# A change to a kernel

A Trainium2 kernel in raw Bass. Each change is traced through the code before it is run; then its result is given, and at the end why.

## The inputs

From the reference program:

~~~python
kernel_name = 'mk_gnn_ffn_d4_gnn_r16_923d71'
~~~

The reference program's inputs, by name, type and shape:

~~~text
x: float32 [625, 512]
src: int32 [10000]
dst: int32 [10000]
edge_attr_128: float32 [10000, 128]
node_vec1: float32 [625, 1]
L0_gnn_eps: float32 []
L0_gnn_W1: float32 [512, 1024]
L0_gnn_b1: float32 [1024]
L0_gnn_g1: float32 [1024]
L0_gnn_be1: float32 [1024]
L0_gnn_W2: float32 [1024, 512]
L0_gnn_b2: float32 [512]
L0_gnn_g2: float32 [512]
L0_gnn_be2: float32 [512]
L0_ffn_router_w: float32 [512, 8]
L0_ffn_w1: float32 [8, 512, 128]
L0_ffn_b1: float32 [8, 128]
L0_ffn_w2: float32 [8, 128, 512]
L0_ffn_b2: float32 [8, 512]
L0_ffn_gamma: float32 [8, 512]
L0_ffn_beta: float32 [8, 512]
L1_gnn_We: float32 [3, 128, 512]
L1_gnn_be: float32 [3, 512]
L1_gnn_eps: float32 [3]
L1_gnn_W1: float32 [3, 512, 512]
L1_gnn_b1: float32 [3, 512]
L1_gnn_W2: float32 [3, 512, 512]
L1_gnn_b2: float32 [3, 512]
L1_gnn_gamma: float32 [3, 512]
L1_gnn_beta: float32 [3, 512]
L1_gnn_Wf: float32 [512, 512]
L1_gnn_bf: float32 [512]
L1_ffn_w_gating: float32 [512, 6]
L1_ffn_gamma: float32 [512]
L1_ffn_w1: float32 [6, 512, 128]
L1_ffn_w2: float32 [6, 128, 512]
L2_gnn_f_w1: float32 [64, 16]
L2_gnn_f_b1: float32 [16]
L2_gnn_f_w2: float32 [16, 16]
L2_gnn_f_b2: float32 [16]
L2_gnn_s1_w: float32 [4, 16, 512]
L2_gnn_s1_b: float32 [4, 512]
L2_gnn_b1_w: float32 [4, 16, 512]
L2_gnn_b1_b: float32 [4, 512]
L2_gnn_wq: float32 [4, 512, 512]
L2_gnn_bq: float32 [4, 512]
L2_gnn_wk: float32 [4, 512, 512]
L2_gnn_bk: float32 [4, 512]
L2_gnn_wv: float32 [4, 512, 512]
L2_gnn_bv: float32 [4, 512]
L2_gnn_wo: float32 [4, 512, 512]
L2_gnn_bo: float32 [4, 512]
L2_gnn_s2_w: float32 [4, 16, 512]
L2_gnn_s2_b: float32 [4, 512]
L2_gnn_b2_w: float32 [4, 16, 512]
L2_gnn_b2_b: float32 [4, 512]
L2_gnn_m_w1: float32 [4, 512, 512]
L2_gnn_m_b1: float32 [4, 512]
L2_gnn_m_w2: float32 [4, 512, 512]
L2_gnn_m_b2: float32 [4, 512]
L2_ffn_router_w: float32 [64, 512]
L2_ffn_bias_corr: float32 [64]
L2_ffn_Wg: float32 [64, 512, 160]
L2_ffn_Wu: float32 [64, 512, 160]
L2_ffn_Wd: float32 [64, 160, 512]
L2_ffn_sWg: float32 [512, 512]
L2_ffn_sWu: float32 [512, 512]
L2_ffn_sWd: float32 [512, 512]
L3_gnn_W1: float32 [512, 512]
L3_gnn_b1: float32 [512]
L3_gnn_W2: float32 [512, 512]
L3_gnn_b2: float32 [512]
L3_ffn_gate_w: float32 [512, 8]
L3_ffn_gate_b: float32 [8]
L3_ffn_w1: float32 [8, 512, 1024]
L3_ffn_b1: float32 [8, 1024]
L3_ffn_w2: float32 [8, 1024, 512]
L3_ffn_b2: float32 [8, 512]
~~~

## The kernel

This version passes the check below. Parts that the changes do not touch are left out, as marked.

~~~python
import concourse.bass as bass
from concourse import mybir
from contextlib import ExitStack
F32 = mybir.dt.float32
BF16 = mybir.dt.bfloat16
F16 = mybir.dt.float16
I32 = mybir.dt.int32
U32 = mybir.dt.uint32
ALU = mybir.AluOpType
ACT = mybir.ActivationFunctionType
AX = mybir.AxisListType
N, E, D = 625, 10000, 512
R = 125
T = N // R
PARTS = ((0, 112), (112, R))
EC = E // R
HF = 313
NP = 2 * HF
KD = D // 128
NSLOT = 84
USED = (E + T * 127) // 128
NOWHERE = 16384
# ... lines 23 to 27 left out
        self.engine, self.sem, self.n = engine, sem, 0
    def mark(self, ins):
        ins.then_inc(self.sem, 1)
        self.n += 1
    def wait(self):
        self.engine.wait_ge(self.sem, self.n)
    def link(self, ins):
        self.mark(ins)
        self.wait()
class Ring:
    def __init__(self, readers, sems, slots):
        self.readers, self.sems, self.slots = readers, sems, slots
# ... lines 40 to 51 left out
def matmul_rows(nc, out, lhs, rhs, nk):
    for k in range(nk):
        last = nc.tensor.matmul(out, lhs(k), rhs(k), start=(k == 0), stop=(k == nk - 1))
    return last
# ... lines 56 to 133 left out
def edges_block(nc, p, b, A):
# ... lines 135 to 141 left out
    G, NG, NB = 10, EC // 10, T
    KR, RG, RR, LG = 6, 4, 3, 4
# ... lines 144 to 147 left out
        at = 8192 + 3968 * (g % 2)
# ... lines 149 to 162 left out
    with nc.Block(no_gpsimd_drain=True) as block:
# ... lines 164 to 252 left out
        def _(dve):
# ... lines 254 to 336 left out
            behind = b.scan_a[0:R, :, :].rearrange("p k j -> p (k j)")[:, 0:NSLOT * NB]\
# ... lines 338 to 423 left out
EARLY = 28
def l0_gnn_block(nc, p, b, A):
# ... lines 426 to 432 left out
    with nc.Block(no_gpsimd_drain=True) as block:
# ... lines 434 to 442 left out
        def _(pool):
            slot = EARLY
# ... lines 445 to 454 left out
        def _(dve):
# ... lines 456 to 475 left out
            rest, rounded = b.V[0:96, 0, :], b.V[0:96, 1, 0:256].bitcast(BF16)
# ... lines 477 to 591 left out
def l0_ffn_block(nc, p, b, A):
# ... lines 593 to 597 left out
    NE, TD = 8, 3
    GA = 3 * R
    TP = T - TD
    TL = 2
# ... lines 602 to 607 left out
    S = [b.H[0:R, :, :], b.V[0:R, :, :], b.P[0:R, :, 0:D]]
    C = b.col_of["f0b1"]
    with nc.Block(no_gpsimd_drain=True) as block:
# ... lines 611 to 710 left out
        def _(pool):
            pool.wait_ge(p.f0_gamma, 32)
            for e in range(NE):
                first = TL if e == NE - 1 else 0
# ... lines 715 to 734 left out
                pe.wait_ge(s["xt_ready"], tiles)
# ... lines 736 to 841 left out
def l1_gnn_block(nc, p, b, A, hb):
# ... lines 843 to 856 left out
    NL, GR, HR, PR, G = 3, 12, 8, 3, 4
    arrived = p.sems(*(f"g1_rows_in{u}" for u in range(GR)))
# ... lines 859 to 873 left out
    NE, NF = 6, 64
# ... lines 875 to 898 left out
    with nc.Block(no_gpsimd_drain=True) as block:
        @block.sync
        def _(sp):
            def row(i, name_at, of):
# ... lines 903 to 952 left out
            for n in range(2):
                sp.wait_ge(s["affine_zero"], n + 1)
                for part in range(2):
                    at = 1024 * n + 512 * part
# ... lines 957 to 992 left out
        def _(pe):
# ... lines 994 to 1001 left out
            def first(layer, m, bank, group, half):
# ... lines 1003 to 1065 left out
            def next_condition(t):
# ... lines 1067 to 1072 left out
                for i in range(2):
                    last = nc.tensor.matmul(b.ps[0:R, COND[t][i], :], b.GT[32 * i:32 * i + 32, t * R:(t + 1) * R],
                                            b.affine[0][32 * i:32 * i + 32, i * D:(i + 1) * D], start=True, stop=True,
                                            tile_position=(32 * i, 0))
# ... lines 1077 to 1586 left out
def l2_gnn_block(nc, p, b, A):
# ... lines 1588 to 1593 left out
    NL, NH = 4, 4
    NJ = NH * T
    Wq, Wk, Wv, Wo, M1, M2 = (b.W[:, 2048 * i:2048 * (i + 1)].rearrange("p (k n) -> p k n", k=KD) for i in range(6))
    P = [b.P[0:R, u, :] for u in range(5)]
# ... lines 1598 to 1604 left out
    QA, TL = (20, 21, 22, 25), (16, 17)
# ... lines 1606 to 1613 left out
    with nc.Block(no_gpsimd_drain=True) as block:
        @block.sync
        def _(sp):
# ... lines 1617 to 1620 left out
            for layer in range(NL - 1):
                sb, rows = A["L2_gnn_sb"][layer + 1], A["L2_gnn_rows"][layer + 1]
# ... lines 1623 to 1647 left out
        def _(pool):
            def add_row(layer, n, t):
                pool.wait_ge(s["y_ready"], norm(layer, n, t))
                at, done = (512, s["bo_added"]) if n == 0 else (1024, s["mb2_added"])
# ... lines 1652 to 1663 left out
        def _(pe):
# ... lines 1665 to 1670 left out
            def cond(layer, n, t):
# ... lines 1672 to 1675 left out
                for a in range(2):
                    last = nc.tensor.matmul(b.ps[0:R, 6 + a, :], b.GT[32 * a:32 * a + 32, t * R:(t + 1) * R],
                                            b.affine[n][32 * a:32 * a + 32, a * D:(a + 1) * D], start=True, stop=True,
                                            tile_position=(32 * a, 0))
# ... lines 1680 to 1692 left out
            def value(layer, t):
# ... lines 1694 to 1831 left out
        def _(act):
# ... lines 1833 to 1866 left out
            def attended_out(layer, j):
# ... lines 1868 to 1871 left out
                nc.scalar.activation(OT[t % 2][:, h, :], b.ps[:, 4, 0:R], ACT.Copy).then_inc(s["ot_out"], 1)
# ... lines 1873 to 1921 left out
        def _(dve):
# ... lines 1923 to 1973 left out
            for layer in range(NL):
# ... lines 1975 to 1977 left out
                for m in range(NH):
                    dve.wait_ge(s["q_mm"], NH * layer + m + 1)
# ... lines 1980 to 1983 left out
                for i in range(NJ):
                    t = i // NH
                    if i < NH:
                        dve.wait_ge(s["qb_mm"], NH * layer + i + 1)
# ... lines 1988 to 2024 left out
                        norm_second(layer + 1, 0, t)
                        norm_third(layer + 1, 0, t)
# ... lines 2027 to 2037 stand in the diff
    sW = [b.W[:, 2048 * i:2048 * (i + 1)].rearrange("p (k n) -> p k n", k=KD) for i in range(3)]
    units = [(m, lo, hi) for m in range(KD) for lo, hi in ((0, 3 * R), (3 * R, N))]
    pf, lf = (x[:, :, :].rearrange("p t n -> p (t n)") for x in (b.P, b.LOGC))
    ht, vf = (x[:, :, :].rearrange("p t n -> p (t n)") for x in (b.HT, b.V))
    TE = T * NE
    def table(at, n=TE):
        return pf[0:R, at:at + n]
    def by_tile(x):
        return x.rearrange("p (t e) -> p t e", t=T)
    picks = table(0, K * TE)
    scores, biased, masked = (by_tile(table(1920 + TE * i)) for i in range(3))
    found, found_int = table(2880, T * K), table(2912, T * K).bitcast(I32)
    in_slot_int, slot_int = (table(2944 + 32 * i, T * K).bitcast(I32) for i in range(2))
    in_slot, slot = (table(3008 + 32 * i, T * K) for i in range(2))
    group_pick = table(2880, TG * T * NG).rearrange("p (k t g) -> p k t g", k=TG, t=T)
    hot = b.RB[0:R, 512:512 + TE]
    prod = ht[0:R, 2560:2560 + K * TE]
    up = [vf[:, 384 * i:384 * (i + 1)] for i in range(2)]
# ... lines 2056 to 2065 stand in the diff
        @block.sync
        def _(sp):
# ... lines 2068 to 2080 stand in the diff
                nc.gpsimd.memset(x, 0.0).then_inc(s["cleared"], 1)
            for j, (m, lo, hi) in enumerate(units):
                pool.wait_ge(s["read"], 2 * (j + 1))
# ... lines 2084 to 2088 left out
            pool.wait_ge(s["cleared"], 6)
            for sl in range(r.GR):
                r.gather(pool, sl)
        @block.tensor
        def _(pe):
# ... lines 2094 to 2100 left out
            def down(t):
                pe.wait_ge(s["hidden"], 7 if t < 2 else 8)
                matmul_rows(nc, b.ps[0:R, DOWN[t], :], lambda k: b.HT[:, k, t * R:(t + 1) * R],
                            lambda k: sW[2][:, k, :], KD).then_inc(s["down_mm"], 1)
# ... lines 2105 to 2118 left out
            for t in range(T - 1):
                nc.tensor.matmul(by_tile(b.ps[0:R, 6, 0:TE])[:, t + 1:T, :], b.ones[0:R, 0:R],
# ... lines 2121 to 2123 left out
            pe.wait_ge(s["slots"], 1)
            nc.tensor.matmul(b.ps[0:NE, 4, 2:3], b.tri[0:NE, 0:NE], slots, start=True, stop=True)\
                .then_inc(s["first_mm"], 1)
            unit(5)
            pe.wait_ge(s["first"], 1)
# ... lines 2129 to 2142 stand in the diff
        def _(act):
            act.wait_ge(s["logits"], 1)
            nc.scalar.activation(scores, by_tile(b.ps[0:R, 7, 0:TE]), ACT.Sigmoid).then_inc(s["scores"], 1)
            for j, (m, lo, hi) in enumerate(units):
                act.wait_ge(s["gate_mm"], j + 1)
                nc.scalar.activation(b.HT[:, m, lo:hi], b.ps[:, 2 * (j % 2), 0:hi - lo], ACT.Silu).then_inc(s["read"], 1)
# ... lines 2149 to 2151 left out
                nc.scalar.activation(up[j % 2][:, 0:hi - lo], b.ps[:, 2 * (j % 2) + 1, 0:hi - lo], ACT.Copy)\
                    .then_inc(s["read"], 1)
        @block.vector
        def _(dve):
# ... lines 2156 to 2158 left out
            group, gh = b.gate_tmp[0:R, :, :], b.gate_hot[0:R, :, :]
# ... lines 2160 to 2194 left out
            for k in range(K):
                c.mark(v.tensor_tensor(by_tile(picks[:, k * TE:(k + 1) * TE]),
                                       b.iota[0:R, 0:NE].unsqueeze(1).to_broadcast(wide),
                                       idxf[0:R, :, k:k + 1].to_broadcast(wide), ALU.is_equal))
            c.wait()
            v.reduce_sum(hot, picks.rearrange("p (k a) -> p a k", k=K), AX.X).then_inc(s["hot"], 1)
# ... lines 2201 to 2203 left out
            c.link(v.reduce_sum(b.few[0:R, 0, 0:T], r.gates.rearrange("p (k t) -> p t k", k=K), AX.X))
            c.link(v.tensor_scalar(b.few[0:R, 0, 0:T], b.few[0:R, 0, 0:T], 1e-20, None, ALU.add))
            c.link(v.reciprocal(b.few[0:R, 1, 0:T], b.few[0:R, 0, 0:T]))
# ... lines 2207 to 2246 stand in the diff
                v.tensor_tensor(b.X[0:R, t, :], b.X[0:R, t, :], b.ps[0:R, DOWN[t], :], ALU.add).then_inc(s["added"], 1)
    close_retired(retired)
class Route:
    def __init__(self, nc, b, A, ne, k, ns, rows):
        self.nc, self.b, self.A = nc, b, A
        self.ne, self.k, self.ns, self.rows = ne, k, ns, rows
    def expert(self, sp, sl):
        return sp.value_load(self.b.slot_expert[0:1, sl:sl + 1], min_val=0, max_val=self.ne - 1)
    def weights(self, name, e):
        return self.A[name][bass.ds(e, 1), :, :].rearrange("a p n -> p (a n)")
    def gather(self, pool, sl):
        self.nc.gpsimd.indirect_dma_start(
            self.in_rows[sl % self.GR], None, self.b.node_rows,
            bass.IndirectOffsetOnAxis(ap=self.b.slot_node[:, sl:sl + 1], axis=0), bounds_check=N - 1,
            oob_is_err=False).then_inc(self.arrived[sl % self.GR], 16)
    def scatter(self, pool, sl, out, done):
        self.nc.gpsimd.indirect_dma_start(
# ... lines 2264 to 2285 stand in the diff
        super().__init__(nc, b, A, *args)
        self.w_first = [b.W[:, 4096 * u:4096 * (u + 1)] for u in range(2)]
# ... lines 2288 to 2290 left out
        self.gates = b.LOGC[:, :, :].rearrange("p t n -> p (t n)")[0:R, 608:608 + T * self.k]
    def load_first(self, sp, sl):
        u = sl % 2
        e = self.expert(sp, sl)
        sp.dma_start(self.w_first[u], self.weights("L3_ffn_w1", e)).then_inc(self.w1_in[u], 16)
        sp.dma_start(self.bias[u], self.weights("L3_ffn_b1", e)).then_inc(self.w1_in[u], 16)
    def load_second(self, sp, sl):
        u = sl % 2
        sp.dma_start(self.w_second[u], self.weights("L3_ffn_w2", self.expert(sp, sl))).then_inc(self.w2_in[u], 16)
# ... lines 2300 to 2306 stand in the diff
                   "d_mm", "y_mm", "copied")
    w_in, arrived, rows = r.w_in, r.arrived, r.in_rows
    scattered = r.scattered = p.sems(*(f"f2_rows_out{u}" for u in range(YR)))
    p.g3_weights, p.g3_rows, p.f3_in = p.sems("g3_weights_in", "g3_rows_in", "f3_in")
    Wgu = [x.rearrange("p (k n) -> p k n", k=KD) for x in r.w_gu]
    ht = b.HT[:, :, :].rearrange("p k n -> p (k n)")
    xT = [ht[:, 512 * i:512 * (i + 1)].rearrange("p (k n) -> p k n", k=KD) for i in range(2)]
    hid = [ht[:, 1024 + HM * i:1024 + HM * (i + 1)] for i in range(4)]
    rest = [ht[:, 1536 + 128 * i:1664 + 128 * i] for i in range(2)]
# ... lines 2316 to 2321 stand in the diff
            sp.dma_start(W1[:, :], A["L3_gnn_W12"][:, 0:2048]).then_inc(p.g3_weights, 16)
            sp.dma_start(W2[:, :], A["L3_gnn_W12"][:, 2048:4096]).then_inc(p.g3_weights, 16)
            sp.dma_start(b.RB[:, 0:1024], A["L3_gnn_b12"].partition_broadcast(128)).then_inc(p.g3_rows, 16)
# ... lines 2325 to 2453 stand in the diff
    NE, K, NS, K2 = r3.ne, r3.k, r3.ns, r2.k
    TE = T * NE
    s = semaphores(p, "g3", "chain", "in0", "in1", "in2", "in3", "in4", "summed", "var", "std", "xn_ready", "t_mm", "xt_ready",
                   "deg_mm", "deg_read", "row_summed", "biased", "agg_mm", "agg_ready", "first_mm", "first_read", "second_mm",
                   "var2", "std2", "yn_ready", "t2_mm", "yt_ready", "logits", "hot", "shifted", "exp", "counted", "slots",
                   "base_mm", "base", "behind", "placed", "expert_mm", "expert", "gates_ready", "gates_mm", "gates_out",
                   "place_hot", "table_mm", "node", "row", "b2_mm", "b2_added", "numbered", "values", "b2_zero")
    tile_in = [s[f"in{t}"] for t in range(T)]
    r3.w1_in, r3.w2_in = p.sems("f3_w1_in0", "f3_w1_in1"), p.sems("f3_w2_in0", "f3_w2_in1")
    r3.arrived = p.sems(*(f"f3_rows_in{u}" for u in range(r3.GR)))
# ... lines 2464 to 2467 left out
    rows = [b.W[0:R, 3072 * t:3072 * (t + 1)].rearrange("p (k d) -> p k d", k=K2) for t in range(T)]
    back = r2.rows[1024:1024 * (K2 + 1), :].rearrange("(k n) d -> n k d", k=K2)
    gate_b, B2 = b.RB[:, 1856:1864], b.RB[:, 1024:1536]
    lf = b.LOGC[:, :, :].rearrange("p t n -> p (t n)")
# ... lines 2472 to 2475 left out
    value, value_int = lf[0:R, 512:512 + T * K], lf[0:R, 544:544 + T * K].bitcast(I32)
    slots, slots_int, slots_sh = lf[0:NE, 1152:1153], lf[0:NE, 1154:1155].bitcast(I32), lf[0:NE, 1156:1157].bitcast(I32)
    base, ends = lf[0:NE, 1158:1159], lf[0:NE, 1160:1161]
    diag, behind = lf[0:NE, 1216:1216 + NE], lf[0:NE, 1280:1280 + NS]
    place_hot = [lf[0:R, 1408 + 128 * i:1536 + 128 * i] for i in range(T * K)]
    slot_value = [lf[0:R, 2688 + 18 * i:2688 + 18 * i + NS] for i in range(T * K)]
    row_float = lf[:, 1312:1312 + NS]
# ... lines 2483 to 2486 left out
    found, in_slot, slot = (lf[0:R, 3040 + 12 * i:3040 + 12 * i + T * K] for i in range(3))
    found_int, in_slot_int, slot_int = (lf[0:R, 3076 + 12 * i:3076 + 12 * i + T * K].bitcast(I32) for i in range(3))
# ... lines 2489 to 2492 left out
    with nc.Block(no_gpsimd_drain=True) as block:
        @block.sync
        def _(sp):
            for u in range(len(r2.scattered)):
                sp.wait_ge(r2.scattered[u], 16 * len(range(u, r2.ns, len(r2.scattered))))
            for t in range(T):
                for lo, hi in PARTS:
                    sp.dma_start(rows[t][lo:hi], back[t * R + lo:t * R + hi, :, :]).then_inc(tile_in[t], 16)
# ... lines 2501 to 2514 left out
            sp.wait_ge(s["expert"], 1)
# ... lines 2516 to 2518 left out
            sp.wait_ge(p.f3_stored, 32 * (T + K))
            sp.wait_ge(s["row"], 1)
        @block.gpsimd
        def _(pool):
            nc.gpsimd.memset(no_rows, 0.0).then_inc(s["b2_zero"], 1)
            nc.gpsimd.memset(B2, 0.0).then_inc(s["b2_zero"], 1)
            nc.gpsimd.iota(value_int, pattern=[[1024, K], [R, T]], base=1024 - NOWHERE, channel_multiplier=1)\
                .then_inc(s["numbered"], 1)
            pool.wait_ge(s["numbered"], 1)
            nc.gpsimd.tensor_copy(value, value_int).then_inc(s["values"], 1)
# ... lines 2529 to 2534 left out
            pool.wait_ge(p.f3_stored, 32 * (T + K))
# ... lines 2536 to 2539 left out
        def _(pe):
            def turned(t):
# ... lines 2542 to 2544 left out
                if t >= 2:
                    pe.wait_ge(s["xt_ready"], t - 1)
# ... lines 2547 to 2573 left out
            for t in range(T):
# ... lines 2575 to 2579 left out
                pe.wait_ge(s["xt_ready"], t + 1)
# ... lines 2581 to 2730 left out
            v.tensor_copy(slots, slots_sh).then_inc(s["slots"], 1)
# ... lines 2732 to 2737 left out
            v.tensor_scalar(diag, b.ident[0:NE, 0:NE], base, 128.0, ALU.mult, ALU.mult).then_inc(s["base"], 1)
            c.link(v.tensor_tensor(ends, base, slots, ALU.add))
            v.tensor_scalar(behind, b.iota[0:NE, 0:NS], ends, None, ALU.is_ge).then_inc(s["behind"], 1)
# ... lines 2741 to 2752 left out
            v.tensor_copy(b.slot_expert[:, 0:NS], b.slot_weight[:, 0:NS]).then_inc(s["expert"], 1)
# ... lines 2754 to 2768 left out
            v.tensor_copy(b.slot_row[:, 0:NS], row_float).then_inc(s["row"], 1)
# ... lines 2770 to 2779 left out
def l3_routed_block(nc, p, b, A, r, out):
    NS, U, GR, YR, H2 = r.ns, 2, r.GR, 4, 2 * D // 128
# ... lines 2782 to 2785 left out
    rows = [b.V[0:R, t, :] for t in range(T)], [b.H[0:R, t, :] for t in range(T)]
    node_hot = b.XT[:, :, :].rearrange("p k n -> p (k n)")[:, 0:N]
    last_rows = b.result[(r.ns - 1) % 4]
    w1_in, w2_in, arrived = r.w1_in, r.w2_in, r.arrived
    scattered = r.scattered = p.sems(*(f"f3_rows_out{u}" for u in range(YR)))
# ... lines 2791 to 2793 left out
    xT = [ht[:, 512 * i:512 * (i + 1)].rearrange("p (k n) -> p k n", k=KD) for i in range(2)]
    hT = [ht[:, 1024 * (i + 1):1024 * (i + 2)].rearrange("p (k n) -> p k n", k=H2) for i in range(2)]
    with nc.Block(no_gpsimd_drain=True) as block:
        @block.sync
        def _(sp):
# ... lines 2799 to 2805 left out
            for t in range(T):
                for k in range(r.k):
                    at = 1024 * (k + 1) + t * R
                    for lo, hi in PARTS:
                        sp.dma_start(rows[k][t][lo:hi], r.rows[at + lo:at + hi, :]).then_inc(tile_in[t], 16)
# ... lines 2811 to 2816 left out
        def _(pool):
            for sl in range(NS - 1):
                pool.wait_ge(s["copied"], sl + 1)
                r.scatter(pool, sl, b.result[sl % YR][:, :], scattered[sl % YR])
                if sl + GR < NS:
                    pool.wait_ge(s["x_mm"], sl + 1)
                    r.gather(pool, sl + GR)
        @block.tensor
        def _(pe):
            def rows_transposed(sl):
                pe.wait_ge(arrived[sl % GR], 16 * (sl // GR + 1))
                if sl:
                    pe.wait_ge(s["xt_ready"], sl)
                for k in range(KD):
                    last = nc.tensor.transpose(b.ps[:, 0, k * 128:(k + 1) * 128],
                                               r.in_rows[sl % GR][:, k * 128:(k + 1) * 128], b.ident[:, :])
                last.then_inc(s["x_mm"], 1)
            rows_transposed(0)
            for sl in range(NS):
                u = sl % U
                pe.wait_ge(s["xt_ready"], sl + 1)
                pe.wait_ge(w1_in[u], 32 * (sl // U + 1))
                for m in range(H2):
                    if sl or m >= 4:
                        pe.wait_ge(s["hidden_ready"], sl * H2 + m - 3)
                    matmul_rows(nc, b.ps[:, 1 + m % 4, 0:128], lambda k: W1[u][:, k, m * 128:(m + 1) * 128],
                                lambda k: xT[u][:, k, :], KD).then_inc(s["hidden_mm"], 1)
# ... lines 2844 to 2847 left out
                if sl >= 2:
                    pe.wait_ge(s["copied"], sl - 1)
                matmul_rows(nc, b.ps[:, 6 + u, :], lambda k: hT[u][:, k, :], lambda k: W2[u][:, k, :], H2)\
                    .then_inc(s["y_mm"], 1)
            pe.wait_ge(s["summed"], 1)
            pe.wait_ge(s["hidden_ready"], NS * H2)
            pe.wait_ge(s["copied"], NS)
# ... lines 2855 to 2858 left out
        def _(act):
            for sl in range(NS):
                u = sl % U
                act.wait_ge(w1_in[u], 32 * (sl // U + 1))
                for m in range(H2):
                    act.wait_ge(s["hidden_mm"], sl * H2 + m + 1)
                    if m == 0 and sl >= 2:
                        act.wait_ge(s["y_mm"], sl - 1)
# ... lines 2867 to 2869 left out
        def _(dve):
            v = nc.vector
            def rows_out(sl):
                dve.wait_ge(s["x_mm"], sl + 1)
                if sl >= 2:
                    dve.wait_ge(s["hidden_mm"], (sl - 1) * H2)
                v.tensor_scalar(xT[sl % U], b.ps[:, 0, :].rearrange("p (k n) -> p k n", k=KD), 1.0, None, ALU.mult)\
                    .then_inc(s["xt_ready"], 1)
            rows_out(0)
            for sl in range(NS):
# ... lines 2880 to 2891 left out
                dve.wait_ge(s["y_mm"], sl + 1)
                if sl >= YR:
                    dve.wait_ge(scattered[sl % YR], 16 * (sl // YR))
                v.tensor_scalar(b.result[sl % YR][:, :], b.ps[:, 6 + sl % U, :], 1.0, None, ALU.mult)\
                    .then_inc(s["copied"], 1)
# ... lines 2897 to 2903 left out
def build(nc, A, out, hb, route2, route3):
    ctx = ExitStack()
    with ctx:
# ... lines 2907 to 2909 left out
        b.ps = ctx.enter_context(nc.psum_tensor("ps", [128, 8, 512], F32))
        b.slot = lambda j: b.ps[:, 2 * j:2 * j + 2, :]
# ... lines 2912 to 2920 left out
        b.LOGC = sb("LOGC", [128, T, NP])
        b.P = sb("P", [128, T, NP])
        b.W = sb("W", [128, 16384])
        b.RB = sb("RB", [128, 2048])
        b.ident, b.tri = sb("ident", [128, 128]), sb("tri", [128, 128])
        b.ones = sb("ones", [128, 128])
        b.iota = sb("iota", [128, 640])
# ... lines 2928 to 2932 left out
        b.col_of, at = {}, 0
# ... lines 2934 to 2955 left out
        b.few, b.few_int = sb("few", [128, 5, T]), sb("few_int", [128, 2, T], I32)
# ... lines 2957 to 2961 left out
        pf, lf = (x[:, :, :].rearrange("p t n -> p (t n)") for x in (b.P, b.LOGC))
        b.hot = [pf[:, 128 * u:128 * u + R] for u in range(SLOT_UNROLL)]
        b.attr = [pf[:, 512 + 128 * u:640 + 128 * u] for u in range(SLOT_UNROLL)]
        b.eid = lf[:, 128:128 + EC]
        b.slot_src, b.slot_edge, b.slot_off = (lf[:, 512 + 128 * i:512 + 128 * i + NSLOT].bitcast(I32) for i in range(3))
# ... lines 2967 to 2974 stand in the diff
        b.PT = ht[:, 0:T * NP].rearrange("p (t n) -> p t n", t=T)
        b.affine = [b.W[:, 14336 + 1024 * n:14336 + 1024 * (n + 1)] for n in range(2)]
        at = [0]
        def take(n):
            at[0] += n
            return ht[:, at[0] - n:at[0]]
# ... lines 2981 to 2983 left out
        b.place = take(3 * EC).bitcast(I32).rearrange("p (a j) -> p a j", a=3)
        b.slot_tile = take(NSLOT)
        b.slot_int = take(4 * NSLOT).bitcast(I32).rearrange("p (a j) -> p a j", a=4)
# ... lines 2987 to 2999 left out
def _layout(inputs):
# ... lines 3001 to 3003 left out
    def rows(x):
# ... lines 3005 to 3014 left out
        for at in (0, 32):
# ... lines 3016 to 3064 left out
def kernel(**inputs):
# ... lines 3066 to 3069 left out
    arrays = {f"in_{k}": v for k, v in _layout(inputs).items()}
    A = {k[3:]: nc.dram_tensor(k, v.shape, mybir.dt.from_np(v.dtype), kind="ExternalInput").ap()
         for k, v in arrays.items()}
# ... lines 3073 to 3080 stand in the diff
    r = run_bass_kernel_spmd(nc, [arrays], core_ids=[0])
    got = np.asarray(r.results[0]["out"])
    return got.reshape(R, T, D).transpose(1, 0, 2).reshape(N, D)
~~~

## The check

Each version is built for the chip and then run in the instruction-level simulator with its race detector on. The run must end, and the outputs must be finite and agree with the reference within bounds. A version can fail by a data race, a semaphore race, a deadlock, NaN or inf, wrong values, a read of memory that it has not written, or a refusal by the build. The simulator fills memory that was never written with NaN and refuses most reads of bytes that still belong to an earlier tile.

## Change 1, to the kernel above

~~~diff
--- before.py
+++ after.py
@@ -2027,11 +2027,11 @@
     close_retired(retired)
 def l2_experts_block(nc, p, b, A, r):
     retired = retire(p)
-    NE, NG, TG, K, NS = r.ne, 8, 4, r.k, r.ns
+    NE, NG, TG, K, NU, NH = r.ne, 8, 4, r.k, r.ns, 2 * r.ns
     RING = 6
     s = semaphores(p, "f2", "chain", "logits", "scores", "gate_mm", "up_mm", "silu", "read", "hidden", "hot", "counted",
                    "slots", "first_mm", "first", "behind", "placed", "expert_mm", "expert", "place_hot", "table_mm", "node",
-                   "row", "down_mm", "added", "numbered", "values", "cleared")
+                   "row", "down_mm", "added", "numbered", "values", "cleared", "order", "used")
     r.w_in = p.sems(*(f"f2_w_in{u}" for u in range(r.WR)))
     r.rest_in = p.sems(*(f"f2_rest_in{u}" for u in range(r.RR)))
     r.arrived = p.sems(*(f"f2_rows_in{u}" for u in range(r.GR)))
@@ -2056,10 +2056,11 @@
     value, value_int = lf[0:R, 512:512 + T * K], lf[0:R, 544:544 + T * K].bitcast(I32)
     slots, slots_int, slots_sh = lf[0:NE, 1152:1153], lf[0:NE, 1154:1155].bitcast(I32), lf[0:NE, 1156:1157].bitcast(I32)
     first, ends = lf[0:NE, 1158:1159], lf[0:NE, 1160:1161]
-    diag, behind = lf[0:NE, 1216:1216 + NE], lf[0:NE, 1280:1280 + NS]
-    place_hot = [lf[0:R, 1408 + 128 * i:1536 + 128 * i] for i in range(RING)]
-    slot_value = [lf[0:R, 2176 + 96 * i:2176 + 96 * i + NS] for i in range(RING)]
-    row_float = lf[:, 2752:2752 + NS]
+    diag, behind = lf[0:NE, 1216:1216 + NE], lf[0:NE, 1280:1280 + NH]
+    place_hot = [lf[0:R, 1408 + 64 * i:1472 + 64 * i] for i in range(RING)]
+    slot_value = [lf[0:R, 1792 + 128 * i:1792 + 128 * i + NH] for i in range(RING)]
+    order, order_int = lf[:, 2560:2560 + NH], lf[:, 2752:2752 + NH].bitcast(I32)
+    row_float = lf[:, 2912:2912 + NU]
     tops, idx, idxf = b.top_val, b.top_idx, b.top_idxf
     DOWN = (0, 1, 2, 3, 5)
     with nc.Block(no_gpsimd_drain=True) as block:
@@ -2068,13 +2069,20 @@
             clear_retired(sp, retired)
             sp.wait_ge(p.f2_stored, 32 * T)
             sp.wait_ge(s["expert"], 1)
-            for sl in range(r.early):
-                r.load_weights(sp, sl)
+            sp.wait_ge(s["used"], 1)
+            for u in range(r.early):
+                for h in range(2):
+                    r.load_weights(sp, u, h)
             sp.wait_ge(s["row"], 1)
         @block.gpsimd
         def _(pool):
             nc.gpsimd.iota(value_int, pattern=[[1024, K], [R, T]], base=1024 - NOWHERE, channel_multiplier=1)\
                 .then_inc(s["numbered"], 1)
+            nc.gpsimd.iota(order_int[:, 0:NU], pattern=[[1, NU]], base=0, channel_multiplier=0).then_inc(s["order"], 1)
+            nc.gpsimd.iota(order_int[:, NU:NH - 1], pattern=[[1, NU // 4], [NU // 4, 4]], base=NU, channel_multiplier=0)\
+                .then_inc(s["order"], 1)
+            nc.gpsimd.iota(order_int[:, NH - 1:NH], pattern=[[1, 1]], base=NH - 1, channel_multiplier=0)\
+                .then_inc(s["order"], 1)
             pool.wait_ge(s["numbered"], 1)
             nc.gpsimd.tensor_copy(value, value_int).then_inc(s["values"], 1)
             for x in (*r.in_rows[0:4], vf[:, 375:384], vf[:, 634:2048]):
@@ -2129,14 +2137,17 @@
             nc.tensor.matmul(by_tile(b.ps[0:R, 6, 0:TE]), b.ones[0:NE, 0:R],
                              diag.unsqueeze(1).to_broadcast([NE, T, NE]), start=False, stop=True).then_inc(s["placed"], 1)
             pe.wait_ge(s["behind"], 1)
-            nc.tensor.matmul(b.ps[:, 4, 128:128 + NS], b.ones[0:NE, :], behind, start=True, stop=True)\
+            nc.tensor.matmul(b.ps[:, 4, 128:128 + NH], b.ones[0:NE, :], behind, start=True, stop=True)\
                 .then_inc(s["expert_mm"], 1)
             unit(6)
             unit(7)
             for j in range(T * K):
                 pe.wait_ge(s["place_hot"], 2 * (j + 1))
-                nc.tensor.matmul(b.ps[:, 7, 0:NS], place_hot[j % RING], slot_value[j % RING],
-                                 start=(j == 0), stop=(j == T * K - 1)).then_inc(s["table_mm"], 1)
+                for h in range(2):
+                    last = nc.tensor.matmul(b.ps[64 * h:64 * h + 64, 7, 0:NU], place_hot[j % RING],
+                                            slot_value[j % RING][:, NU * h:NU * (h + 1)], start=(j == 0),
+                                            stop=(j == T * K - 1), tile_position=(0, 64 * h))
+                last.then_inc(s["table_mm"], 1)
             for t in range(T):
                 down(t)
         @block.scalar
@@ -2207,40 +2218,45 @@
             c.link(v.tensor_tensor(by_place(r.gates), by_place(r.gates),
                                    b.few[0:R, 1, 0:T].unsqueeze(1).to_broadcast([R, K, T]), ALU.mult))
             dve.wait_ge(s["counted"], 1)
-            c.link(v.tensor_scalar(slots, b.ps[0:NE, 4, 0:1], 127.0, None, ALU.add))
+            c.link(v.tensor_scalar(slots, b.ps[0:NE, 4, 0:1], 63.0, None, ALU.add))
             c.link(v.tensor_copy(slots_int, slots))
-            c.link(v.tensor_scalar(slots_sh, slots_int, 7, None, ALU.arith_shift_right))
+            c.link(v.tensor_scalar(slots_sh, slots_int, 6, None, ALU.arith_shift_right))
             v.tensor_copy(slots, slots_sh).then_inc(s["slots"], 1)
             dve.wait_ge(s["slots"], 1)
+            dve.wait_ge(s["order"], 3)
+            c.mark(v.tensor_copy(order, order_int))
             dve.wait_ge(s["first_mm"], 1)
             c.link(v.tensor_copy(first, b.ps[0:NE, 4, 2:3]))
-            v.tensor_scalar(diag, b.ident[0:NE, 0:NE], first, 128.0, ALU.mult, ALU.mult).then_inc(s["first"], 1)
+            v.tensor_scalar(diag, b.ident[0:NE, 0:NE], first, 64.0, ALU.mult, ALU.mult).then_inc(s["first"], 1)
             c.link(v.tensor_tensor(ends, first, slots, ALU.add))
-            v.tensor_scalar(behind, b.iota[0:NE, 0:NS], ends, None, ALU.is_ge).then_inc(s["behind"], 1)
+            v.tensor_scalar(behind, order[0:NE, :], ends, None, ALU.is_ge).then_inc(s["behind"], 1)
             dve.wait_ge(s["placed"], 1)
             c.link(v.tensor_tensor(by_place(prod), by_place(picks), over_places(b.ps[0:R, 6, 0:TE]), ALU.mult))
             c.link(v.reduce_sum(found, prod.rearrange("p (a e) -> p a e", e=NE), AX.X))
             c.link(v.tensor_copy(found_int, found))
-            c.mark(v.tensor_scalar(in_slot_int, found_int, 127, None, ALU.bitwise_and))
-            c.link(v.tensor_scalar(slot_int, found_int, 7, None, ALU.arith_shift_right))
+            c.mark(v.tensor_scalar(in_slot_int, found_int, 63, None, ALU.bitwise_and))
+            c.link(v.tensor_scalar(slot_int, found_int, 6, None, ALU.arith_shift_right))
             c.mark(v.tensor_copy(in_slot, in_slot_int))
             c.link(v.tensor_copy(slot, slot_int))
             dve.wait_ge(s["expert_mm"], 1)
-            c.link(v.tensor_scalar(b.slot_weight[:, 0:NS], b.ps[:, 4, 128:128 + NS], float(NE - 1), None, ALU.min))
-            v.tensor_copy(b.slot_expert[:, 0:NS], b.slot_weight[:, 0:NS]).then_inc(s["expert"], 1)
+            c.link(v.tensor_scalar(b.slot_weight[:, 0:NH], b.ps[:, 4, 128:128 + NH], float(NE - 1), None, ALU.min))
+            v.tensor_copy(b.slot_expert[:, 0:NH], b.slot_weight[:, 0:NH]).then_inc(s["expert"], 1)
+            dve.wait_ge(s["expert"], 1)
+            c.link(v.tensor_scalar(b.slot_weight[:, 0:NH], b.ps[:, 4, 128:128 + NH], float(NE), None, ALU.is_lt))
+            v.tensor_copy(r.slot_used, b.slot_weight[:, 0:NH]).then_inc(s["used"], 1)
             dve.wait_ge(s["values"], 1)
             for j in range(T * K):
                 if j >= RING:
                     dve.wait_ge(s["table_mm"], j - RING + 1)
-                v.tensor_scalar(place_hot[j % RING], b.iota[0:R, 0:128], in_slot[:, j:j + 1], None, ALU.is_equal)\
+                v.tensor_scalar(place_hot[j % RING], b.iota[0:R, 0:64], in_slot[:, j:j + 1], None, ALU.is_equal)\
                     .then_inc(s["place_hot"], 1)
-                v.tensor_scalar(slot_value[j % RING], b.iota[0:R, 0:NS], slot[:, j:j + 1], value[:, j:j + 1],
+                v.tensor_scalar(slot_value[j % RING], order[0:R, :], slot[:, j:j + 1], value[:, j:j + 1],
                                 ALU.is_equal, ALU.mult).then_inc(s["place_hot"], 1)
             dve.wait_ge(s["table_mm"], T * K)
-            c.link(v.tensor_scalar(row_float, b.ps[:, 7, 0:NS], float(NOWHERE), None, ALU.add))
-            v.tensor_copy(b.slot_row[:, 0:NS], row_float).then_inc(s["row"], 1)
+            c.link(v.tensor_scalar(row_float, b.ps[:, 7, 0:NU], float(NOWHERE), None, ALU.add))
+            v.tensor_copy(b.slot_row[:, 0:NU], row_float).then_inc(s["row"], 1)
             dve.wait_ge(s["row"], 1)
-            v.tensor_scalar(b.slot_node[:, 0:NS], b.slot_row[:, 0:NS], 1023 + NOWHERE, None, ALU.bitwise_and)\
+            v.tensor_scalar(b.slot_node[:, 0:NU], b.slot_row[:, 0:NU], 1023 + NOWHERE, None, ALU.bitwise_and)\
                 .then_inc(s["node"], 1)
             for t in range(T):
                 dve.wait_ge(s["down_mm"], t + 1)
@@ -2264,22 +2280,24 @@
             self.rows, bass.IndirectOffsetOnAxis(ap=self.b.slot_row[:, sl:sl + 1], axis=0), out, None,
             bounds_check=1024 * (self.k + 1) - 1, oob_is_err=False).then_inc(done, 16)
 class ExpertSlots(Route):
-    WR, RR, GR, GU, early = 8, 4, 8, KD * 320, 4
+    WR, RR, GR, GU, early = 8, 2, 8, KD * 320, 2
     def __init__(self, nc, b, A, *args):
         super().__init__(nc, b, A, *args)
         at = [1792 * ((u + 4) % self.WR) for u in range(self.WR)]
         self.w_all = [b.W[:, x:x + 1792] for x in at]
         self.w_gu = [b.W[:, x:x + self.GU] for x in at]
         self.w_down = [b.W[:, x + self.GU:x + 1792] for x in at]
-        self.w_rest = [b.W[:, 14336 + 512 * g:14848 + 512 * g] for g in range(self.RR)]
+        self.w_rest = [b.W[:, 14336 + 1024 * g:15360 + 1024 * g] for g in range(self.RR)]
+        self.slot_used = b.LOGC[:, :, :].rearrange("p t n -> p (t n)")[:, 1024:1024 + 2 * self.ns].bitcast(I32)
         self.in_rows = [*b.gathered, *(b.V[:, t, :] for t in range(4))]
         self.gates = b.LOGC[:, :, :].rearrange("p t n -> p (t n)")[0:R, 576:576 + T * self.k]
-    def load_weights(self, sp, sl):
-        u, q = sl % self.WR, 32 * (sl % 4)
+    def load_weights(self, sp, u, h):
+        sl, home, q = self.ns * h + u, (2 * u + h) % self.WR, 32 * (u % 4)
         e = self.expert(sp, sl)
-        sp.dma_start(self.w_all[u], self.weights("L2_ffn_Wgud", e)).then_inc(self.w_in[u], 16)
-        sp.dma_start(self.w_rest[sl // 4 % self.RR][q:q + 32], self.weights("L2_ffn_Wd_rest", e))\
-            .then_inc(self.rest_in[sl // 4 % self.RR], 16)
+        used = sp.value_load(self.slot_used[0:1, sl:sl + 1], min_val=0, max_val=1)
+        sp.dma_start(self.w_all[home], self.weights("L2_ffn_Wgud", e), cond=used).then_inc(self.w_in[home], 16)
+        sp.dma_start(self.w_rest[u // 4 % self.RR][q:q + 32, 512 * h:512 * (h + 1)], self.weights("L2_ffn_Wd_rest", e),
+                     cond=used).then_inc(self.rest_in[u // 4 % self.RR], 16)
 class WideExpertSlots(Route):
     GR, early = 4, 2
     def __init__(self, nc, b, A, *args):
@@ -2300,7 +2318,7 @@
 def l2_routed_blocks(nc, p, b, A, r):
     retired = retire(p)
     HE, HM = 160, 128
-    NS, WR, RR, GR, YR, LAG = r.ns, r.WR, r.RR, r.GR, 4, 7
+    NU, WR, RR, GR, YR, LAG = r.ns, r.WR, r.RR, r.GR, 4, 6
     W1 = b.H[:, :, :].rearrange("p t n -> p (t n)")[:, 0:2048]
     W2 = b.P[:, :, :].rearrange("p t n -> p (t n)")[:, 0:2048]
     s = semaphores(p, "f2x", "x_mm", "xt_ready", "gu_mm", "silu", "h_ready", "h_mm", "ht_ready", "rest_mm", "rest_ready",
@@ -2316,6 +2334,11 @@
     sil = [ht[:, 1792 + HE * i:1792 + HE * (i + 1)] for i in range(2)]
     hT = [ht[:, 2112 + 128 * i:2240 + 128 * i] for i in range(4)]
     restT = [ht[:, 2624 + 128 * i:2752 + 128 * i] for i in range(2)]
+    HALF = (slice(0, 64), slice(64, 128))
+    def members(g):
+        return min(4, NU - 4 * g)
+    def ends_group(u):
+        return u % 4 == 3 or u == NU - 1
     with nc.Block(no_gpsimd_drain=True) as block:
         @block.sync
         def _(sp):
@@ -2325,129 +2348,143 @@
             sp.dma_start(b.router[:, 0:KD * 8], A["L3_ffn_gate_w"]).then_inc(p.f3_in, 16)
             sp.dma_start(b.RB[:, 1856:1864], A["L3_ffn_gate_b"].partition_broadcast(128)).then_inc(p.f3_in, 16)
             clear_retired(sp, retired)
-            for sl in range(r.early, NS):
-                if sl >= WR:
-                    sp.wait_ge(s["d_mm"], sl - WR + 1)
-                if sl >= 4 * RR:
-                    sp.wait_ge(s["y_mm"], 4 * (sl // 4 - RR + 1))
-                r.load_weights(sp, sl)
+            for u in range(r.early, NU):
+                if 2 * u >= WR:
+                    sp.wait_ge(s["d_mm"], u - WR // 2 + 1)
+                if u >= 4 * RR:
+                    sp.wait_ge(s["y_mm"], 4 * (u // 4 - RR + 1))
+                for h in range(2):
+                    r.load_weights(sp, u, h)
         @block.gpsimd
         def _(pool):
-            def scatter(sl):
-                pool.wait_ge(s["copied"], sl + 1)
-                r.scatter(pool, sl, b.result[sl % YR][:, :], scattered[sl % YR])
-            for sl in range(NS + LAG):
-                if sl + GR < NS:
-                    pool.wait_ge(s["x_mm"], sl + 1)
-                    r.gather(pool, sl + GR)
-                if sl >= LAG:
-                    scatter(sl - LAG)
+            def scatter(u):
+                pool.wait_ge(s["copied"], u + 1)
+                r.scatter(pool, u, b.result[u % YR][:, :], scattered[u % YR])
+            for u in range(NU + LAG):
+                if u + GR < NU:
+                    pool.wait_ge(s["x_mm"], u + 1)
+                    r.gather(pool, u + GR)
+                if u >= LAG:
+                    scatter(u - LAG)
         @block.tensor
         def _(pe):
-            def rows_transposed(sl):
-                pe.wait_ge(arrived[sl % GR], 16 * (sl // GR + 1))
-                if sl:
-                    pe.wait_ge(s["xt_ready"], sl)
+            def rows_transposed(u):
+                pe.wait_ge(arrived[u % GR], 16 * (u // GR + 1))
+                if u:
+                    pe.wait_ge(s["xt_ready"], u)
                 for k in range(KD):
                     last = nc.tensor.transpose(b.ps[:, 0, k * 128:(k + 1) * 128],
-                                               rows[sl % GR][:, k * 128:(k + 1) * 128], b.ident[:, :])
+                                               rows[u % GR][:, k * 128:(k + 1) * 128], b.ident[:, :])
                 last.then_inc(s["x_mm"], 1)
-            def gate_up(sl):
-                pe.wait_ge(s["xt_ready"], sl + 1)
-                pe.wait_ge(w_in[sl % WR], 16 * (sl // WR + 1))
-                if sl >= 2:
-                    pe.wait_ge(s["h_ready"], 2 * (sl - 1))
-                matmul_rows(nc, b.ps[:, 1 + sl % 2, 0:2 * HE], lambda k: xT[sl % 2][:, k, :],
-                            lambda k: Wgu[sl % WR][:, k, :], KD).then_inc(s["gu_mm"], 1)
+            def gate_up(u):
+                pe.wait_ge(s["xt_ready"], u + 1)
+                for h in range(2):
+                    pe.wait_ge(w_in[(2 * u + h) % WR], 16 * ((2 * u + h) // WR + 1))
+                if u >= 2:
+                    pe.wait_ge(s["h_ready"], 2 * (u - 1))
+                for k in range(KD):
+                    for h in range(2):
+                        last = nc.tensor.matmul(b.ps[HALF[h], 1 + u % 2, 0:2 * HE], xT[u % 2][:, k, HALF[h]],
+                                                Wgu[(2 * u + h) % WR][:, k, :], start=(k == 0), stop=(k == KD - 1),
+                                                tile_position=(0, 64 * h))
+                last.then_inc(s["gu_mm"], 1)
             def rest_transposed(g):
-                pe.wait_ge(s["h_ready"], 8 * (g + 1))
-                pe.wait_ge(s["ht_ready"], 4 * (g + 1))
+                pe.wait_ge(s["h_ready"], 2 * (4 * g + members(g)))
+                if g:
+                    pe.wait_ge(s["rest_ready"], g)
                 nc.tensor.transpose(b.ps[:, 3, 256:384], rest[g % 2], b.ident[:, :]).then_inc(s["rest_mm"], 1)
-            def hidden_transposed(sl):
-                pe.wait_ge(s["h_ready"], 2 * (sl + 1))
-                if sl:
-                    pe.wait_ge(s["ht_ready"], sl)
-                if sl % 4 == 0 and sl:
-                    pe.wait_ge(s["rest_ready"], sl // 4)
-                nc.tensor.transpose(b.ps[:, 3, 128 * (sl % 2):128 * (sl % 2) + 128], hid[sl % 4], b.ident[:, :])\
+            def hidden_transposed(u):
+                pe.wait_ge(s["h_ready"], 2 * (u + 1))
+                if u:
+                    pe.wait_ge(s["ht_ready"], u)
+                if u % 4 == 0 and u:
+                    pe.wait_ge(s["rest_ready"], u // 4)
+                nc.tensor.transpose(b.ps[:, 3, 128 * (u % 2):128 * (u % 2) + 128], hid[u % 4], b.ident[:, :])\
                     .then_inc(s["h_mm"], 1)
-            def down(sl):
-                pe.wait_ge(s["ht_ready"], sl + 1)
-                if sl >= 4:
-                    pe.wait_ge(s["copied"], sl - 3)
-                nc.tensor.matmul(b.ps[:, 4 + sl % 4, :], hT[sl % 4], r.w_down[sl % WR], start=True, stop=False)\
-                    .then_inc(s["d_mm"], 1)
+            def down(u):
+                pe.wait_ge(s["ht_ready"], u + 1)
+                if u >= 4:
+                    pe.wait_ge(s["copied"], u - 3)
+                for h in range(2):
+                    last = nc.tensor.matmul(b.ps[HALF[h], 4 + u % 4, :], hT[u % 4][:, HALF[h]],
+                                            r.w_down[(2 * u + h) % WR], start=True, stop=False, tile_position=(0, 64 * h))
+                last.then_inc(s["d_mm"], 1)
             def rest_down(g):
                 pe.wait_ge(s["rest_ready"], g + 1)
-                pe.wait_ge(r.rest_in[g % RR], 64 * (g // RR + 1))
-                for q in range(4):
+                pe.wait_ge(r.rest_in[g % RR], 32 * sum(members(i) for i in range(g % RR, g + 1, RR)))
+                for q in range(members(g)):
                     group = slice(32 * q, 32 * q + 32)
-                    nc.tensor.matmul(b.ps[:, 4 + q, :], restT[g % 2][group], r.w_rest[g % RR][group], start=False, stop=True,
-                                     tile_position=(32 * q, 0)).then_inc(s["y_mm"], 1)
+                    for h in range(2):
+                        last = nc.tensor.matmul(b.ps[HALF[h], 4 + q, :], restT[g % 2][group, HALF[h]],
+                                                r.w_rest[g % RR][group, 512 * h:512 * (h + 1)], start=False, stop=True,
+                                                tile_position=(32 * q, 64 * h))
+                    last.then_inc(s["y_mm"], 1)
             rows_transposed(0)
-            for sl in range(NS + 2):
-                if sl + 1 < NS:
-                    rows_transposed(sl + 1)
-                if sl >= 5 and sl % 4 == 1:
-                    rest_transposed(sl // 4 - 1)
-                if sl < NS:
-                    gate_up(sl)
-                if 0 <= sl - 1 < NS:
-                    hidden_transposed(sl - 1)
-                if 0 <= sl - 2 < NS:
-                    down(sl - 2)
-                if sl >= 5 and sl % 4 == 1:
-                    rest_down(sl // 4 - 1)
+            for u in range(NU + 1):
+                if u + 1 < NU:
+                    rows_transposed(u + 1)
+                if u:
+                    hidden_transposed(u - 1)
+                    if ends_group(u - 1):
+                        rest_transposed((u - 1) // 4)
+                if u < NU:
+                    gate_up(u)
+                if u:
+                    down(u - 1)
+                    if ends_group(u - 1):
+                        rest_down((u - 1) // 4)
         @block.scalar
         def _(act):
-            def rows_out(sl):
-                act.wait_ge(s["x_mm"], sl + 1)
-                if sl >= 2:
-                    act.wait_ge(s["gu_mm"], sl - 1)
-                nc.scalar.activation(xT[sl % 2], b.ps[:, 0, :].rearrange("p (k n) -> p k n", k=KD), ACT.Copy)\
+            def rows_out(u):
+                act.wait_ge(s["x_mm"], u + 1)
+                if u >= 2:
+                    act.wait_ge(s["gu_mm"], u - 1)
+                nc.scalar.activation(xT[u % 2], b.ps[:, 0, :].rearrange("p (k n) -> p k n", k=KD), ACT.Copy)\
                     .then_inc(s["xt_ready"], 1)
             rows_out(0)
-            for sl in range(NS):
-                if sl + 1 < NS:
-                    rows_out(sl + 1)
-                act.wait_ge(s["gu_mm"], sl + 1)
-                if sl >= 2:
-                    act.wait_ge(s["h_ready"], 2 * (sl - 1))
-                nc.scalar.activation(sil[sl % 2], b.ps[:, 1 + sl % 2, 0:HE], ACT.Silu).then_inc(s["silu"], 1)
+            for u in range(NU):
+                if u + 1 < NU:
+                    rows_out(u + 1)
+                act.wait_ge(s["gu_mm"], u + 1)
+                if u >= 2:
+                    act.wait_ge(s["h_ready"], 2 * (u - 1))
+                nc.scalar.activation(sil[u % 2], b.ps[:, 1 + u % 2, 0:HE], ACT.Silu).then_inc(s["silu"], 1)
         @block.vector
         def _(dve):
             v = nc.vector
-            for sl in range(NS + 6):
-                if sl >= 6:
-                    q = sl - 6
-                    dve.wait_ge(s["y_mm"], 4 * (q // 4 + 1))
-                    if q >= YR:
-                        dve.wait_ge(scattered[q % YR], 16 * (q // YR))
-                    v.tensor_scalar(b.result[q % YR][:, :], b.ps[:, 4 + q % 4, :], 1.0, None, ALU.mult).then_inc(s["copied"], 1)
-                if sl >= 5 and sl % 4 == 1 and sl < NS + 2:
-                    g = sl // 4 - 1
-                    dve.wait_ge(s["rest_mm"], g + 1)
-                    if g >= 2:
-                        dve.wait_ge(s["y_mm"], 4 * (g - 1))
-                    v.tensor_scalar(restT[g % 2], b.ps[:, 3, 256:384], 1.0, None, ALU.mult).then_inc(s["rest_ready"], 1)
-                if sl < NS:
-                    g, at = sl // 4, 32 * (sl % 4)
-                    dve.wait_ge(s["silu"], sl + 1)
-                    if sl >= 4:
-                        dve.wait_ge(s["h_mm"], sl - 3)
-                    v.tensor_tensor(hid[sl % 4], sil[sl % 2][:, 0:HM], b.ps[:, 1 + sl % 2, HE:HE + HM], ALU.mult)\
-                        .then_inc(s["h_ready"], 1)
-                    if g >= 2:
-                        dve.wait_ge(s["rest_mm"], g - 1)
-                    v.tensor_tensor(rest[g % 2][:, at:at + 32], sil[sl % 2][:, HM:HE],
-                                    b.ps[:, 1 + sl % 2, HE + HM:2 * HE], ALU.mult).then_inc(s["h_ready"], 1)
-                if 0 <= sl - 1 < NS:
-                    q = sl - 1
+            for u in range(NU + 5):
+                if 0 <= u - 1 < NU:
+                    q = u - 1
                     dve.wait_ge(s["h_mm"], q + 1)
+                    if ends_group(q):
+                        dve.wait_ge(s["rest_mm"], q // 4 + 1)
                     if q >= 4:
                         dve.wait_ge(s["d_mm"], q - 3)
                     v.tensor_scalar(hT[q % 4], b.ps[:, 3, 128 * (q % 2):128 * (q % 2) + 128], 1.0, None, ALU.mult)\
                         .then_inc(s["ht_ready"], 1)
+                    if ends_group(q):
+                        g = q // 4
+                        if g >= 2:
+                            dve.wait_ge(s["y_mm"], 4 * (g - 1))
+                        v.tensor_scalar(restT[g % 2], b.ps[:, 3, 256:384], 1.0, None, ALU.mult)\
+                            .then_inc(s["rest_ready"], 1)
+                if u >= 5:
+                    q = u - 5
+                    dve.wait_ge(s["y_mm"], 4 * (q // 4) + members(q // 4))
+                    if q >= YR:
+                        dve.wait_ge(scattered[q % YR], 16 * (q // YR))
+                    v.tensor_scalar(b.result[q % YR][:, :], b.ps[:, 4 + q % 4, :], 1.0, None, ALU.mult).then_inc(s["copied"], 1)
+                if u < NU:
+                    g, at = u // 4, 32 * (u % 4)
+                    dve.wait_ge(s["silu"], u + 1)
+                    if u >= 4:
+                        dve.wait_ge(s["h_mm"], u - 3)
+                    v.tensor_tensor(hid[u % 4], sil[u % 2][:, 0:HM], b.ps[:, 1 + u % 2, HE:HE + HM], ALU.mult)\
+                        .then_inc(s["h_ready"], 1)
+                    if g >= 2:
+                        dve.wait_ge(s["rest_mm"], g - 1)
+                    v.tensor_tensor(rest[g % 2][:, at:at + 32], sil[u % 2][:, HM:HE],
+                                    b.ps[:, 1 + u % 2, HE + HM:2 * HE], ALU.mult).then_inc(s["h_ready"], 1)
     close_retired(retired)
 def l3_block(nc, p, b, A, r2, r3):
     retired = retire(p)
@@ -2967,8 +3004,8 @@
         b.slot_dst = lf[:, 896:896 + NSLOT]
         b.idx = lf[:, 1024:1024 + 2 * EC].rearrange("p (a j) -> p a j", a=2)
         b.result = b.message
-        b.slot_node, b.slot_row, b.slot_expert = (lf[:, 128 * i:128 * i + 92].bitcast(I32) for i in range(3))
-        b.slot_weight = lf[:, 384:384 + 92]
+        b.slot_node, b.slot_row, b.slot_expert = (lf[:, 128 * i:128 * i + 122].bitcast(I32) for i in range(3))
+        b.slot_weight = lf[:, 384:384 + 122]
         b.node_rows = hb
         b.EAT = b.W[:, 0:NSLOT * 128]
         ht = b.HT[:, :, :].rearrange("p k n -> p (k n)")
@@ -3073,8 +3110,8 @@
     out = nc.dram_tensor("out", (R, T * D), F32, kind="ExternalOutput").ap()
     hb = nc.dram_tensor("node_rows", (N, D), F32).ap()
     routes = []
-    for i, (ne, k, ns) in enumerate(((64, 6, 92), (8, 2, 17))):
-        assert ns * 128 >= k * N + ne * 127 - 127
+    for i, (ne, k, ns, size) in enumerate(((64, 6, 61, 64), (8, 2, 17, 128))):
+        assert ns * 128 // size >= (k * N + ne * (size - 1)) // size
         rows = nc.dram_tensor(f"result_rows{i}", (1024 * (k + 1), D), F32).ap()
         routes.append((ne, k, ns, rows))
     build(nc, A, out, hb, *routes)
~~~

### Trace

1. Hunks in order.
- `l2_experts_block` head: `NU` = 61, `NH` = 122, semaphores `order` and `used`.
- LOGC map: `behind` widens, `place_hot`, `slot_value` and `row_float` move, `order` and `order_int` are new.
- SP: early loads become two pairs, after `used`. Pool: three iotas.
- PE: `behind` matmul is 122 wide; the table matmul is split into two 64-row halves in bank 7.
- DVE: slot size 64 instead of 128, and `slot_used` is made.
- `ExpertSlots`: RR = 2, early = 2, wider `w_rest`, conditional DMAs.
- `l2_routed_blocks`: PE, ACT, DVE, Pool and SP loops by pair `u`; LAG 6.
- `build`: slot arrays 122 wide; `kernel`: ns 61, size 64.

2. LOGC columns (3130 in all). `slot_node` 0–121, `slot_row` 128–249, `slot_expert` 256–377, `slot_weight` 384–505, `value` 512, `value_int` 544, gates 576–605, r3 gates from 608, `slot_used` 1024–1145, `slots` 1152 on, `diag` 1216–1279, `behind` 1280–1401, `place_hot` 1408–1791, `slot_value` 1792 to 2432+122 = 2554, `order` 2560–2681, `order_int` 2752–2873, `row_float` 2912–2972. Nothing overlaps among the printed names.

3. Is the permutation right? The second iota fills position 61+4i+j with 61+i+15j, i < 15, j < 4: each of 61..120 once; the last position gets 121. `behind` compares `order` with `ends`, and `slot_value` compares `order` with the block rank, so expert and rows of a position use the same rank. The count bound is (3750+64·63)//64 = 121 ≤ 122, and the assertion holds. Shift 6, mask 63, 64.0 and +63 agree.

4. Are `order` reads ordered? DVE waits `s["order"], 3`, all the increments there are. The copy is `c.mark`, and the following `c.link` waits for the full chain count before `behind`. Closed.

5. `slot_weight` is overwritten by the `is_lt`. The `slot_expert` copy reading it increments `expert`, and `dve.wait_ge(s["expert"], 1)` precedes the overwrite. The `is_lt` rereads bank 4 after `expert_mm`; later PE units use banks 0–3, the table bank 7, `down` 0–3 and 5. No collision. SP waits `used` before `value_load`.

6. Table matmul: `lhsT` is [125, 64], output `b.ps[64*h:64*h+64, 7, 0:61]`, position (0, 64h). Does the second `start` clear the first half? The Trainium skill's PSUM page gives the zero region as bank × the quadrants written, so partitions 0–63 and 64–127 are independent; it also allows different column tiles into one bank. The increment sits on the last matmul, and the TensorE page has matmuls complete in program order. `row_float` then reads all 128 partitions, all written.

7. Weights memory. `w_all` homes 0–3 are W 7168–14335, away from `sW` 0–6143, so early pairs 0 and 1 are safe. `w_rest` ends at 14336+2048 = 16384. Home (2u+h)%8: u=4 reuses homes 0, 1; SP waits `d_mm` ≥ 1, which is `down(0)`, after its `gate_up`. u=8 reuses `w_rest[0]` after `y_mm` ≥ 4, group 0 complete. u=60: `d_mm` ≥ 57, `y_mm` ≥ 4·14 = 56, group 13 done. Good.

8. Wait counts: `w_in` expects 16·((2u+h)//8+1), one DMA per home per four pairs. `rest_in`: g=0 needs 32·4 = 128, with eight DMAs of 16. g=15: groups 1,3,…,15 hold 28+1 = 29 members, so 928, as posted. This requires the conditional DMA to post its increment when skipped; that is inside the builder and not shown.

9. What does an unused half read? Stale W. Its rows have index 16384, beyond both `bounds_check` values, so they are neither gathered nor stored, and halves have separate PSUM rows. But `gate_up` still reads the unused half's weights, so bytes of W that were never written could fail the check. L2's printed weights cover W 0–12287; earlier users of 12288–16383 are left out except `affine`, so whether those bytes were ever written is not settled here. Home 3's first use is position 62, rank 76, loaded if more than 76 blocks are used; mean membership of 58.6 over 64 experts makes that likely. A first-time unused `w_rest` part feeds only its own discarded half.

10. Pipeline start. PE u=0: transpose 0 and 1, `gate_up(0)`. u=1: transpose 2 (`xt_ready` 2), `hidden_transposed(0)` (`h_ready` 2 from DVE trip 0), `gate_up(1)`, `down(0)` needing `ht_ready` 1 from DVE trip 1, whose first act is hT(0). ACT `rows_out(2)` needs `gu_mm` 1. No cycle.

11. Group end, u=4. PE: `hidden_transposed(3)`, `rest_transposed(0)` (`h_ready` 8), `gate_up(4)`, `down(3)`, `rest_down(0)`. DVE trip 4 waits `h_mm` 4 and `rest_mm` 1, then reads bank 3 twice. Could PE write bank 3 during DVE's read? `hidden_transposed(3)` waits `ht_ready` 3, the rest transpose precedes the `rest_mm` that DVE waits for, and `hidden_transposed(4)` waits `ht_ready` 4 and `rest_ready` 1. Closed.

12. Banks 4–7. `down(4)` waits `copied` 1; DVE trip 5 does hT(4) (`d_mm` 1), then copy 0 (`y_mm` 4). `down(7)` waits `copied` 4, so `rest_down(1)` meets no reader. For `down` against `rest_down`, row tiles differ in size on one bank; the first takes all rows, so they cannot run in separate row groups together. Within one `rest_down` bank the row tile is the same for both halves.

13. Ring with LAG 6: copy 4 at DVE trip 9 waits scatter(0), issued at Pool trip 6 after `x_mm` 7, reached at PE u=5. Pool trip 66 scatters 60. The tail: u=61 does `hidden_transposed(60)`, `rest_transposed(15)` with `h_ready` 122, `rest_ready` 15; `y_mm` reaches 61; copy 60 at DVE trip 65 waits 4·15+1 = 61. `l3_block` derives its scatter totals from `r2.ns` = 61. Consistent.

14. Buffer reuse: `sil` via `h_ready` 2(u−1), `hid` via `h_mm` u−3, hT via `d_mm` q−3, `restT` via `y_mm` 4(g−1), `rest` via `rest_mm` g−1. Each matches its reader.

15. Weighing: no certain fault appears. The riskiest new access is the stale-weight read under `cond=used`, contained by the out-of-range index 16384 in `scatter` and the half-wise PSUM rows, provided old W is finite and skipped DMAs still count. Next is the 32-row by 64-column tile in `rest_down`. The forecast is a pass with those reservations.

Verdict before the run: it passes the check (chance of passing: 72 in 100).

### Result

The version passed the check. It also gave the right result on a Trainium2 chip.

## Why change 1 passed

A near version failed with a data race:

~~~text
PsumBankConflict: PSUM bank conflict (core 0): DVE READ(ps) and the earlier PE WRITE(ps) both use PSUM bank 3, partitions 0-31, and nothing orders them: the earlier instruction is PE instruction #4491 and engine DVE is only synchronized with PE instructions through #4490.
Prior Instruction I-30624 :  PE Matmult wait:S[f2x_h_ready]>=8 out=[dt.float32@ps_set+1792:[[4096, 128], [1, 128]]] in=[dt.float32@ident_set:[[128, 128], [1, 128]], dt.float32@HT_set+1536:[[5008, 128], [1, 128]]] start_tensor_calc=True stop_tensor_calc=True is_transpose=True tile_size=(128, 128) tile_position=(0, 0)  update:S[f2x_rest_mm]++1
[cut]
~~~

From that version to this one:

~~~diff
--- before.py
+++ after.py
@@ -2457,4 +2457,6 @@
                     q = u - 1
                     dve.wait_ge(s["h_mm"], q + 1)
+                    if ends_group(q):
+                        dve.wait_ge(s["rest_mm"], q // 4 + 1)
                     if q >= 4:
                         dve.wait_ge(s["d_mm"], q - 3)
@@ -2463,5 +2465,4 @@
                     if ends_group(q):
                         g = q // 4
-                        dve.wait_ge(s["rest_mm"], g + 1)
                         if g >= 2:
                             dve.wait_ge(s["y_mm"], 4 * (g - 1))
~~~

The tightest place is PSUM bank 3. For u = 4, PE issues `hidden_transposed(3)` and then, because `ends_group(3)` is true, `rest_transposed(0)`. Both write bank 3, at different columns. DVE's `hT` copy reads that bank at the same time of the loop. Waiting for `h_mm` 4 alone orders DVE only behind the first transpose; the second can still be writing.

The line that keeps it right is `dve.wait_ge(s["rest_mm"], q // 4 + 1)`, placed under `if ends_group(q):` before the `hT` read. In the near version that wait came after the `hT` copy, just before the `restT` copy.

The message fits. The PE instruction waits `f2x_h_ready` >= 8, which is 2·(0+4). Its output offset 1792 is 3·512+256, that is `b.ps[:, 3, 256:384]`, and it updates `f2x_rest_mm`. DVE was synchronized only through #4490, likely `hidden_transposed(3)`.

The deciding rule is on the Trainium skill's PSUM page: two engines on one bank and quadrant collide even at disjoint columns. The message names the bank and the partitions. Moving the other way is closed too, since `hidden_transposed(4)` waits `ht_ready` 4 and `rest_ready` 1. The near version on a chip: not run.

The trace in hindsight. The forecast was right. Step 11 decided it: it has DVE trip 4 wait for `h_mm` 4 and `rest_mm` 1 before reading bank 3, the order the near version lacked. 

Step 13's counts hold on recount: 122 for `h_ready`, 61 for the last `y_mm` wait, Pool trip 66.

Step 8 rested on the unseen increment of a DMA skipped by `cond=used`, and step 9 on unseen earlier writers of W 12288–16383. Both doubts are settled for these inputs by the simulator pass. Step 12's argument about `down` against `rest_down` was partly inference; the right result on the chip agrees with it.

To carry over. When a change moves a second PE write into a PSUM bank and quadrant next to one that another engine is about to read, check that the reader's wait covers the later write before its first read there, or that the later write waits for that read, even when the columns differ.
